# A change to a kernel

A Trainium2 kernel in raw Bass. Each change is traced through the code before it is run; then its result is given, and at the end why.

## The inputs

From the reference program:

~~~python
kernel_name = 'mk_adj_preln_d2_adj_64_445e79'
_drawn_inputs = setup_inputs
def setup_inputs(seed: int = 0):
    np.random.seed(seed)
    _w = jnp.asarray
    def _rec_inputs():
        import jax
        import jax.numpy as jnp
        _gk = jax.random.key(seed)
        x = -0.006082 + 1.001 * jax.random.normal(jax.random.fold_in(_gk, 1), (8192, 64), jnp.float32)
        _w = (1.0 + jnp.arange(8192, dtype=jnp.float32)) ** -0.5
        _w = _w / _w.mean()
        _pij = jnp.clip(0.000488281 * _w[:, None] * _w[None, :], 0.0, 1.0)
        _a = jax.random.uniform(jax.random.fold_in(_gk, 2), (8192, 8192)) < _pij
        adj = _a.astype(jnp.int32)
        return x, adj
    x, adj = _rec_inputs()
    def _L0_gnn_setup():
        import jax, jax.numpy as jnp
        import numpy as np
        ALPHA = 0.2
        NEG_INF = -9000000000000000.0
        key = jax.random.key(seed)
        k1, k2, k3, k4 = jax.random.split(key, 4)
        N, F_IN, F_OUT = (1024, 64, 64)
        h = jax.random.normal(k1, (N, F_IN), dtype=jnp.float32)
        adj = jax.random.randint(k2, (N, N), 0, 2, dtype=jnp.int32)
        lim_W = 1.414 * np.sqrt(6.0 / (F_IN + F_OUT))
        W = jax.random.uniform(k3, (F_IN, F_OUT), minval=-lim_W, maxval=lim_W, dtype=jnp.float32)
        lim_a = 1.414 * np.sqrt(6.0 / (2 * F_OUT + 1))
        a = jax.random.uniform(k4, (2 * F_OUT, 1), minval=-lim_a, maxval=lim_a, dtype=jnp.float32)
        return {'h': h, 'adj': adj, 'W': W, 'a': a}
    _L0_gnn_all = _L0_gnn_setup()
    _L0_gnn_in = {k: v for k, v in _L0_gnn_all.items() if k in ('W', 'a', )}
    del _L0_gnn_all
    def _L1_gnn_setup():
        import jax, jax.numpy as jnp
        import numpy as np
        N = 8192
        F_IN = 64
        F_OUT = 64
        NEG_SLOPE = 0.01
        MASK_FILL = -1000000000000.0
        key = jax.random.key(seed)
        k1, k2, k3, k4 = jax.random.split(key, 4)
        x = jax.random.normal(k1, (N, F_IN), dtype=jnp.float32)
        adj_matrix = jax.random.randint(k2, (N, N), 0, 2, dtype=jnp.int32)
        W = jax.random.normal(k3, (F_IN, F_OUT), dtype=jnp.float32) * (1.0 / np.sqrt(F_IN))
        a = jax.random.normal(k4, (2 * F_IN, 1), dtype=jnp.float32) * (1.0 / np.sqrt(2 * F_IN))
        return {'x': x, 'adj_matrix': adj_matrix, 'W': W, 'a': a}
    _L1_gnn_all = _L1_gnn_setup()
    _L1_gnn_in = {k: v for k, v in _L1_gnn_all.items() if k in ('W', 'a', )}
    del _L1_gnn_all
    return {
        "x": x,
        "adj": adj,
        "L0_gnn_W": _L0_gnn_in["W"],
        "L0_gnn_a": _L0_gnn_in["a"],
        "L1_gnn_W": _L1_gnn_in["W"],
        "L1_gnn_a": _L1_gnn_in["a"],
    }
def setup_inputs(seed=0):
    import zlib
    import numpy as np
    out = dict(_drawn_inputs(seed))
    spreads = {}
    factors = {}
    for name, (base, spread) in spreads.items():
        noise = np.random.default_rng([zlib.crc32(name.encode()), seed]).standard_normal(out[name].shape)
        drawn = base * np.exp(spread * noise) if base else spread * noise
        out[name] = jnp.asarray(drawn.astype(out[name].dtype))
    for name, factor in factors.items():
        out[name] = (out[name] * factor).astype(out[name].dtype)
    return out
~~~

## The kernel

This version passes the check below. Lines that stand in the diff are not repeated here, as marked.

~~~python
# ... lines 1 to 4 stand in the diff
P = 128
BITS = 16
WORDS = P // BITS
CHUNK_BLOCKS = 8
CHUNK = CHUNK_BLOCKS * P
ADJ_SLOTS = 8
EARLY_SLOTS = 4
# ... lines 12 to 17 stand in the diff
TWO_TWICE = 0x4040
ALU = mybir.AluOpType
# ... lines 20 to 25 stand in the diff
U16 = mybir.dt.uint16
U32 = mybir.dt.uint32
def two_layer_graph_attention(nc, x, adj, W0, a0, W1, a1, identity_in, powers_in, out):
    N, F = x.shape
    TILES = N // P
# ... lines 31 to 42 stand in the diff
    x1 = nc.dram_tensor("x_after_layer0", (N, F), F32).ap()
    threshold_dram = [nc.dram_tensor(f"threshold{l}", (BLOCKS, P), F32).ap() for l in range(2)]
    with ExitStack() as ctx:
        def sb(name, shape, dt):
            return ctx.enter_context(nc.sbuf_tensor(name, shape, dt))
        def ps(name, shape, dt=F32):
            return ctx.enter_context(nc.psum_tensor(name, shape, dt))
# ... lines 50 to 56 stand in the diff
        mask = sb("mask", [P, MASK_SLOTS, CHUNK], FP8)
        sign = sb("sign", [P, SIGN_SLOTS, CHUNK], BF16)
        sign_words = sb("sign_words", [P, TW], U16)
        steep_words = sb("steep_words", [P, TW], U16)
        shallow_words = sign_words
        identity = sb("identity", [P, P], F32)
        powers_f = sb("powers_f", [P, WORDS], F32)
        powers = sb("powers", [P, WORDS], BF16)
        s_row = sb("s_row", [P, TILES], F32)
# ... lines 66 to 78 stand in the diff
        cols = small[:, 0:8 * BLOCKS].rearrange("p (a b) -> p a b", a=8)
        sd = small[:, 8 * BLOCKS:10 * BLOCKS].rearrange("p (b t) -> p b t", t=2)
        wT = small[0:F, 10 * BLOCKS:10 * BLOCKS + P]
        dT = small[0:BLOCKS, 10 * BLOCKS + P:10 * BLOCKS + 2 * P]
        spare = sums[:].rearrange("p a b -> p (a b)")
        ones = spare[:, 0:P]
# ... lines 85 to 91 stand in the diff
        feat = [ps(f"feat{h}", [P, 512]) for h in range(2)]
# ... lines 93 to 104 stand in the diff
        wpair_ready = sem("wpair_ready")
        var_ready = sem("var_ready")
        std_ready = sem("std_ready")
        h_ready = sem("h_ready")
        turned = sem("turned")
        hT_ready = sem("hT_ready")
        feat_done = sem("feat_done")
        feat_read = sem("feat_read")
        mean_done = sem("mean_done")
        dmax_ready = sem("dmax_ready")
        dmax_turned = sem("dmax_turned")
        top_ready = sem("top_ready")
        top_spread = sem("top_spread")
        exp_args = sem("exp_args")
        factors_ready = sem("factors_ready")
        thr_ready = sem("thr_ready")
        thr_turned = sem("thr_turned")
        dT_ready = sem("dT_ready")
        values_ready = sem("values_ready")
        mask_ready = sem("mask_ready")
        sign_ready = sem("sign_ready")
        chunk_packed = sem("chunk_packed")
        words_read = sem("words_read")
        split_step = sem("split_step")
        mat_ready = [sem("steep_ready"), sem("shallow_ready")]
        mat_used = [sem("steep_used"), sem("shallow_used")]
        sums_ready = [sem("steep_sums"), sem("shallow_sums")]
        sums_used = sem("sums_used")
        epi = sem("epilogue_step")
        neg_ready = sem("neg_ready")
        exp_ready = sem("exp_ready")
        out_ready = sem("out_ready")
        x_in_loaded = sem("x_in_loaded")
        out_stored = sem("out_stored")
        EPI_STEPS = 7
        block = ctx.enter_context(nc.Block())
        @block.sync
        def _(sp):
            sp.dma_start(identity[:], identity_in).then_inc(consts_in, 16)
            sp.dma_start(powers_f[:], powers_in).then_inc(consts_in, 16)
            def load_adj(k):
                for c in range(CHUNKS):
                    sp.wait_ge(mask_ready, CHUNKS * k + (c - ADJ_SLOTS + 1))
                    sp.dma_start(adj_in[:, c % ADJ_SLOTS, :],
                                 adj[bass.ds(k * P, P), c * CHUNK:(c + 1) * CHUNK]
                                 ).then_inc(adj_loaded[c % ADJ_SLOTS], 16)
            for l, (W, a, _) in enumerate(LAYERS):
                sp.wait_ge(params_free, l + 1)
                for h in range(2):
                    sp.dma_start(w_twice[h * F:(h + 1) * F, :], W).then_inc(params_in, 16)
                    sp.dma_start(wpair[h * F:(h + 1) * F, h, 0:F], W).then_inc(params_in, 16)
                sp.dma_start(a_cols[:], a.rearrange("(t o) u -> o (t u)", t=2),
                             allow_slow_non_contiguous=True).then_inc(params_in, 16)
                if l == 1:
                    sp.wait_ge(out_stored, 16 * TILES)
# ... lines 160 to 170 stand in the diff
                if l == 1:
                    sp.wait_ge(sign_ready, CHUNKS * TILES)
# ... lines 173 to 178 stand in the diff
                                     ).then_inc(adj_loaded[c % ADJ_SLOTS], 16)
                    with sp.Fori(1, TILES) as k:
                        load_adj(k)
        @block.gpsimd
        def _(pool):
            for l in range(2):
                src = x if l == 0 else x1
                dst = x1 if l == 0 else out
                def rows(k, first=False):
                    if not first:
                        pool.wait_ge(out_ready, l * TILES + k)
                    pool.nop(nofuse=True)
                    pool.dma_start(x_in[:], src[bass.ds(k * P, P), :]).then_inc(x_in_loaded, 16)
                    pool.wait_ge(out_ready, l * TILES + k + 1)
                    pool.nop(nofuse=True)
                    pool.dma_start(dst[bass.ds(k * P, P), :], x_out[:]).then_inc(out_stored, 16)
                if l == 1:
                    pool.wait_ge(out_stored, 16 * TILES)
                rows(0, first=(l == 0))
                with pool.Fori(1, TILES) as k:
                    rows(k)
            pool.wait_ge(out_stored, 16 * 2 * TILES)
# ... lines 201 to 206 stand in the diff
                    act.wait_ge(turned, GROUPS * l + g + 1)
                    if g >= 2:
                        act.wait_ge(feat_done, GROUPS * l + g - 1)
                    nc.scalar.copy(hT[:, 2 * (g % 2):2 * (g % 2) + 2, :].rearrange("p a b -> p (a b)")
                                   , turn[g % 2][:, 0:2 * P]).then_inc(hT_ready, 1)
                act.wait_ge(exp_args, l + 1)
                d = sd[:, :, 1]
# ... lines 214 to 223 stand in the diff
                        act.wait_ge(chunk_packed, n - (SIGN_SLOTS - 1))
                    act.nop(nofuse=True)
                    nc.scalar.activation(sign[:, c % SIGN_SLOTS, :], thresholds[:, c * CHUNK:(c + 1) * CHUNK],
                                         ACT.Sign, bias=s_row[:, bass.ds(k, 1)]).then_inc(sign_ready, 1)
                def scaled_sums(k, w):
                    n = l * TILES + k
                    act.wait_ge(mat_used[w], n + 1)
# ... lines 231 to 239 stand in the diff
                def tile(k, first=False, next1=True, next2=True):
                    if not first:
                        scaled_sums(k - 1, 1)
                    for c in range(HALF_CHUNKS, CHUNKS):
                        if next1:
                            signs(k + 1, c)
                        if c == CHUNKS - 2 and not first:
                            negative_exp(k - 1)
                    if next2:
                        signs(k + 2, 0)
                        signs(k + 2, 1)
                    scaled_sums(k, 0)
                    if next2:
                        for c in range(2, HALF_CHUNKS):
                            signs(k + 2, c)
                for c in range(CHUNKS):
                    signs(0, c)
                for c in range(HALF_CHUNKS):
                    signs(1, c)
                tile(0, first=True)
                with act.Fori(1, TILES - 2) as k:
                    tile(k)
                tile(TILES - 2, next2=False)
                tile(TILES - 1, next1=False, next2=False)
                scaled_sums(TILES - 1, 1)
                negative_exp(TILES - 1)
        @block.tensor
# ... lines 267 to 279 stand in the diff
                        b = GROUP * g + 2 * q
                        mm = pe.transpose(turn[g % 2][:, q * P:(q + 1) * P],
                                          hs[:, b:b + 2, :].rearrange("p b f -> p (b f)"), identity[:])
                    mm.then_inc(turned, 1)
                turn_group(0)
                for g in range(GROUPS):
                    if g + 1 < GROUPS:
                        turn_group(g + 1)
                    pe.wait_ge(hT_ready, GROUPS * l + g + 1)
                    if g >= 2:
                        pe.wait_ge(feat_read, GROUPS * l + g - 1)
                    for q in range(2):
                        w = 2 * (F + 2)
# ... lines 293 to 309 stand in the diff
                    if first_in_half and not (l == 0 and isinstance(k, int) and k == 0):
                        pe.wait_ge(words_read, 2 * (l * TILES + k) + half - 1)
                    pe.wait_ge(sign_ready, n + 1)
                    if l == 0:
                        pe.wait_ge(mask_ready, n + 1)
                    pe.nop(nofuse=True)
                    for b in range(CHUNK_BLOCKS):
                        at = (c % HALF_CHUNKS) * CHUNK_BLOCKS + b
                        for kind, tiles, slots in ((0, mask, MASK_SLOTS), (1, sign, SIGN_SLOTS)):
                            if kind == 0 and l == 1:
                                continue
                            mm = pe.matmul(pack[half][:, kind, at * WORDS:(at + 1) * WORDS],
                                           tiles[:, c % slots, b * P:(b + 1) * P], powers[:],
                                           start=True, stop=True)
                    mm.then_inc(chunk_packed, 1)
                def product(k, w, packing):
                    n = l * TILES + k
                    pe.wait_ge(mat_ready[w], n + 1)
                    if not (l == 0 and isinstance(k, int) and k == 0):
# ... lines 329 to 336 stand in the diff
                        if b % MAIN_PER_CHUNK == MAIN_PER_CHUNK - 1 and packing is not None:
                            kk, c0 = packing
                            pack_chunk(kk, c0 + b // MAIN_PER_CHUNK)
                def tile(k, next1=True, next2=True):
                    product(k, 0, (k + 1, HALF_CHUNKS) if next1 else None)
                    product(k, 1, (k + 2, 0) if next2 else None)
                for c in range(CHUNKS):
                    pack_chunk(0, c)
                for c in range(HALF_CHUNKS):
                    pack_chunk(1, c)
                pe.wait_ge(values_ready, l + 1)
                tile(0)
                with pe.Fori(1, TILES - 2) as k:
                    tile(k)
                tile(TILES - 2, next2=False)
                tile(TILES - 1, next1=False, next2=False)
        @block.vector
        def _(dve):
            done = [0]
            def link(ins):
                done[0] += 1
                ins.then_inc(step, 1)
                dve.wait_ge(step, done[0])
            def per_row(col):
                return col.unsqueeze(2).to_broadcast([P, BLOCKS, F])
# ... lines 362 to 391 stand in the diff
                    nc.vector.tensor_copy(xs[:, GROUP * g:GROUP * (g + 1), :], src[:, :, 0:F])
                    nc.vector.tensor_copy(sd[:, GROUP * g:GROUP * (g + 1), :], src[:, :, F:F + 2]
                                          ).then_inc(feat_read, 1)
# ... lines 395 to 407 stand in the diff
                                        ).then_inc(exp_args, 1)
                for v, to in ((d, cols[:, 7, :]), (s, s_row[:])):
                    link(nc.vector.tensor_tensor(cols[:, 0, :], v, v, ALU.mult))
                    link(nc.vector.tensor_scalar(cols[:, 0, :], cols[:, 0, :], NEAR_ZERO ** 2, None, ALU.is_ge))
                    link(nc.vector.tensor_tensor(cols[:, 1, :], v, cols[:, 0, :], ALU.mult))
                    if v is d:
                        link(nc.vector.tensor_scalar(cols[:, 1, :].bitcast(U32), cols[:, 1, :].bitcast(U32),
                                                     1, None, ALU.bitwise_or))
                        link(nc.vector.tensor_scalar(cols[:, 0, :], cols[:, 0, :], -TINY, TINY, ALU.mult, ALU.add))
                        nc.vector.tensor_tensor(to, cols[:, 1, :], cols[:, 0, :], ALU.add).then_inc(thr_ready, 1)
# ... lines 418 to 440 stand in the diff
                    for c in chunks:
                        n = k * CHUNKS + c
                        loads = CHUNKS // ADJ_SLOTS * k + c // ADJ_SLOTS + 1
                        dve.wait_ge(adj_loaded[c % ADJ_SLOTS], 16 * loads)
                        if not (isinstance(k, int) and n < MASK_SLOTS):
                            dve.wait_ge(chunk_packed, n - (MASK_SLOTS - 1))
                        dve.nop(nofuse=True)
                        nc.vector.tensor_scalar(mask[:, c % MASK_SLOTS, :], adj_in[:, c % ADJ_SLOTS, :], 0.0, None,
                                                ALU.is_gt, saturate=False).then_inc(mask_ready, 1)
                def read_words(k, half):
                    n = l * TILES + k
                    dve.wait_ge(chunk_packed, n * CHUNKS + (half + 1) * HALF_CHUNKS)
                    if l == 0:
                        nc.vector.tensor_copy(packed[:, bass.ds(k * TW + half * HW, HW)], pack[half][:, 0, :])
                    if not (l == 0 and isinstance(k, int) and k == 0):
                        dve.wait_ge(mat_ready[1], n)
                    nc.vector.tensor_scalar(sign_words[:, half * HW:(half + 1) * HW], pack[half][:, 1, :],
                                            float(2 ** BITS - 1), 0.5, ALU.add, ALU.mult).then_inc(words_read, 1)
                def split_words(k):
                    n = l * TILES + k
                    if not (l == 0 and isinstance(k, int) and k == 0):
                        dve.wait_ge(mat_ready[0], n)
                    dve.wait_ge(words_read, 2 * n + 2)
                    here = packed[:, bass.ds(k * TW, TW)]
                    nc.vector.tensor_tensor(steep_words[:], here, sign_words[:], ALU.bitwise_and
                                            ).then_inc(split_step, 1)
                    dve.wait_ge(split_step, 2 * n + 1)
                    nc.vector.tensor_tensor(shallow_words[:], here, steep_words[:], ALU.bitwise_xor
                                            ).then_inc(split_step, 1)
                def unpack(k, w):
                    n = l * TILES + k
                    if not (l == 0 and isinstance(k, int) and k == 0):
                        dve.wait_ge(mat_used[w], n)
                    dve.wait_ge(split_step, 2 * n + 1 + w)
                    words = (steep_words, shallow_words)[w][:].rearrange("p (b g) -> p b g", b=BLOCKS)
                    to = work[:, w].bitcast(U16)
                    for b in range(BITS // 2):
                        if b <= 6:
                            shift, op = 6 - b, ALU.logical_shift_left
                        else:
                            shift, op = b - 6, ALU.logical_shift_right
                        ins = nc.vector.tensor_scalar(to[:, :, b * WORDS:(b + 1) * WORDS], words, shift,
                                                      TWO_TWICE, op, ALU.bitwise_and)
                    ins.then_inc(mat_ready[w], 1)
                def epilogue(k, part):
                    n = l * TILES + k
                    at = [0 if part == 0 else 6]
                    def then(ins):
                        at[0] += 1
                        ins.then_inc(epi, 1)
                        dve.wait_ge(epi, n * EPI_STEPS + at[0])
                    if part == 0:
                        if not (l == 0 and isinstance(k, int) and k == 0):
                            dve.wait_ge(epi, n * EPI_STEPS)
# ... lines 495 to 501 stand in the diff
                        den, empty, full, inv = total[:, F:F + 1], e_small[:, 0:1], e_small[:, 1:2], e_small[:, 2:3]
                        then(nc.vector.tensor_scalar(empty, den, 0.0, None, ALU.is_equal))
                        then(nc.vector.tensor_tensor(full, den, empty, ALU.add))
                        then(nc.vector.reciprocal(inv, full))
                        then(nc.vector.tensor_scalar(e_mid[:, 0, :], total[:, 0:F], inv, None, ALU.mult))
                        then(nc.vector.scalar_tensor_tensor(e_mid[:, 0, :], mean_wh[:], empty, e_mid[:, 0, :],
                                                            ALU.mult, ALU.add))
                        nc.vector.tensor_scalar(e_mid[:, 1, :], e_mid[:, 0, :], 0.0, None, ALU.min
                                                ).then_inc(neg_ready, 1)
                        nc.vector.tensor_scalar(e_mid[:, 0, :], e_mid[:, 0, :], 0.0, -1.0, ALU.max, ALU.add
                                                ).then_inc(epi, 1)
                    else:
                        dve.wait_ge(epi, n * EPI_STEPS + 6)
                        dve.wait_ge(exp_ready, n + 1)
                        then(nc.vector.tensor_tensor(e_mid[:, 0, :], e_mid[:, 0, :], e_mid[:, 2, :], ALU.add))
                        dve.wait_ge(x_in_loaded, 16 * (n + 1))
                        if not (l == 0 and isinstance(k, int) and k == 0):
                            dve.wait_ge(out_stored, 16 * n)
                        nc.vector.tensor_tensor(x_out[:], e_mid[:, 0, :], x_in[:], ALU.add).then_inc(out_ready, 1)
                def tile(k, first=False, next1=True, next2=True):
                    H = HALF_CHUNKS
                    if next1:
                        masks(k + 1, H, H + 1)
                    unpack(k, 1)
                    if next1:
                        read_words(k + 1, 0)
                        masks(k + 1, H + 2)
                    if not first:
                        epilogue(k - 1, 0)
                    if next1:
                        masks(k + 1, H + 3)
                    if not first:
                        epilogue(k - 1, 1)
                    if next2:
                        masks(k + 2, 0, 1)
                    if next1:
                        read_words(k + 1, 1)
                        split_words(k + 1)
                        unpack(k + 1, 0)
                    if next2:
                        masks(k + 2, 2, 3)
                dve.wait_ge(thr_stored, 16 * (l + 1))
                masks(0, *range(HALF_CHUNKS))
                masks(0, *range(HALF_CHUNKS, CHUNKS))
                read_words(0, 0)
                masks(1, 0, 1)
                read_words(0, 1)
                split_words(0)
                unpack(0, 0)
                masks(1, *range(2, HALF_CHUNKS))
                tile(0, first=True)
                with dve.Fori(1, TILES - 2) as k:
                    tile(k)
                tile(TILES - 2, next2=False)
                tile(TILES - 1, next1=False, next2=False)
                epilogue(TILES - 1, 0)
                epilogue(TILES - 1, 1)
_INS = ["x", "adj", "L0_gnn_W", "L0_gnn_a", "L1_gnn_W", "L1_gnn_a"]
def kernel(**inputs):
    import concourse.bacc as _bacc
    from concourse import mybir as _mybir
    from concourse.bass_utils import run_bass_kernel_spmd as _run
    nc = _bacc.Bacc("TRN2", target_bir_lowering=False, num_devices=1)
    given = {name: np.ascontiguousarray(inputs[name]) for name in _INS}
    rows = np.arange(P)
    given["identity"] = np.eye(P, dtype=np.float32)
    given["powers"] = np.where((rows[:, None] % BITS) // 2 == np.arange(WORDS)[None, :],
                               2.0 ** (8 * (rows[:, None] % 2) + rows[:, None] // BITS), 0.0).astype(np.float32)
    arrays, args = {}, []
    for name, a in given.items():
        arrays[f"in_{name}"] = a
        args.append(nc.dram_tensor(f"in_{name}", a.shape, _mybir.dt.from_np(a.dtype), kind="ExternalInput").ap())
    n, f = given["x"].shape
    args.append(nc.dram_tensor("out_x", (n, f), _mybir.dt.float32, kind="ExternalOutput").ap())
    two_layer_graph_attention(nc, *args)
    r = _run(nc, [arrays], core_ids=[0])
    return r.results[0]["out_x"]
~~~

## The check

Each version is built for the chip and then run in the instruction-level simulator with its race detector on. The run must end, and the outputs must be finite and agree with the reference within bounds. A version can fail by a data race, a semaphore race, a deadlock, NaN or inf, wrong values, a read of memory that it has not written, or a refusal by the build. The simulator fills memory that was never written with NaN and refuses most reads of bytes that still belong to an earlier tile. The race detector takes semaphore waits and drains, with what follows from them, as order. Queue order serves between TensorE's matmuls and transposes, except in the row-tile case below; on another engine it does not order a compute instruction's write after an earlier compute instruction's read, whatever the distance. It also counts as data races, when nothing orders them, two engines on one PSUM bank and 32-partition quadrant, reads included; two matmuls from different row tiles of one tiling mode into one bank and quadrant; and two Pool instructions in which different Q7 cores both read or both write the same 16 partitions, the cores being counted from each operand's start partition. A wait on an engine's compute instruction covers its earlier compute instructions. Most reads of SBUF or PSUM bytes last written under another tensor's name are refused, padding included.

## Change 1, to the kernel above

~~~diff
--- before.py
+++ after.py
@@ -1,4 +1,5 @@
 from contextlib import ExitStack
+from math import exp
 import numpy as np
 import concourse.bass as bass
 from concourse import mybir
@@ -12,6 +13,8 @@
 MASK_SLOTS = 4
 SIGN_SLOTS = 2
 EPS = 1e-5
+LO = 2.0 ** 11
+TOP = 2.0 ** 14
 SHIFT = 32.0
 TINY = 2.0 ** -61
 NEAR_ZERO = 2.0 ** -60
@@ -20,6 +23,7 @@
 ACT = mybir.ActivationFunctionType
 AX = mybir.AxisListType
 BF16 = mybir.dt.bfloat16
+FP16 = mybir.dt.float16
 FP8 = mybir.dt.float8e4
 F32 = mybir.dt.float32
 I32 = mybir.dt.int32
@@ -31,12 +35,13 @@
     BLOCKS = N // P
     CHUNKS = N // CHUNK
     HALF_CHUNKS = CHUNKS // 2
-    HALF_BLOCKS = BLOCKS // 2
+    HB = BLOCKS // 2
     MAIN_PER_CHUNK = BLOCKS // HALF_CHUNKS
     TW = BLOCKS * WORDS
     HW = TW // 2
     C1 = F + 1
-    COLS = 3 * C1
+    PARTS = (3, 2)
+    COLS = [p * C1 for p in PARTS]
     GROUP = 4
     GROUPS = BLOCKS // GROUP
     LAYERS = ((W0, a0, 0.2), (W1, a1, 0.01))
@@ -50,7 +55,9 @@
         def sem(name):
             return ctx.enter_context(nc.semaphore(name))
         packed = sb("packed_adj", [P, TILES * TW], U16)
-        values = sb("values", [P, 2, BLOCKS, 3, C1], BF16)
+        steep_values = sb("steep_values", [P, BLOCKS, 3, C1], BF16)
+        shallow_values = sb("shallow_values", [P, BLOCKS, 2, C1], FP16)
+        values = [steep_values, shallow_values]
         thresholds = sb("thresholds", [P, N], F32)
         work = sb("work", [P, 2, BLOCKS, P], FP8)
         adj_in = sb("adj_in", [P, ADJ_SLOTS, CHUNK], I32)
@@ -66,13 +73,15 @@
         scale_a = sb("scale_a", [P, TILES], F32)
         scale_c = sb("scale_c", [P, TILES], F32)
         mean_wh = sb("mean_wh", [P, F], F32)
-        sums = sb("sums", [P, 2, COLS], F32)
+        scale_c_lo = sb("scale_c_lo", [P, TILES], F32)
+        sums = sb("sums", [P, sum(PARTS), C1], F32)
         total = sb("total", [P, C1], F32)
         e_small = sb("e_small", [P, 4], F32)
         e_mid = sb("e_mid", [P, 3, F], F32)
         x_in = sb("x_in", [P, F], F32)
         x_out = sb("x_out", [P, F], F32)
         xs = work[:].rearrange("p a b c -> p (a b c)").bitcast(F32).rearrange("p (b f) -> p b f", b=BLOCKS)
+        ts = adj_in[:, 0:EARLY_SLOTS, :].rearrange("p a b -> p (a b)").bitcast(F32).rearrange("p (b f) -> p b f", b=BLOCKS)
         hs = adj_in[:, EARLY_SLOTS:, :].rearrange("p a b -> p (a b)").bitcast(F32).rearrange("p (b f) -> p b f", b=BLOCKS)
         hT = sign[:].rearrange("p a b -> p (a b)").bitcast(F32).rearrange("p (s c) -> p s c", c=P)
         small = mask[:].rearrange("p a b -> p (a b)").bitcast(F32)
@@ -85,7 +94,8 @@
         wpair = spare[:, P:P + 2 * (F + 2)].rearrange("p (a b) -> p a b", a=2)
         w_twice = spare[:, P + 2 * (F + 2):P + 2 * (F + 2) + F]
         a_cols = sb("a_cols", [F, 2], F32)
-        one_col = sb("one_col", [P, 4], F32)
+        one_col = sb("one_col", [P, 8], F32)
+        pair = sb("pair", [2, 2], F32)
         acc = [ps("acc_steep", [P, 512]), ps("acc_shallow", [P, 512])]
         pack = [ps(f"pack{h}", [P, 2, HW]) for h in range(2)]
         turn = [ps(f"turn{h}", [P, 512]) for h in range(2)]
@@ -93,12 +103,19 @@
         consts_in = sem("consts_in")
         params_in = sem("params_in")
         adj_loaded = [sem(f"adj_loaded{i}") for i in range(ADJ_SLOTS)]
-        x_loaded = sem("x_loaded")
+        x_loaded = [sem(f"x_loaded{h}") for h in range(2)]
+        row_squares = sem("row_squares")
+        norm_done = sem("norm_done")
+        norm_ready = sem("norm_ready")
+        centred = sem("centred")
+        squared = sem("squared")
+        thr_rows_ready = sem("thr_rows_ready")
+        scaled = sem("scaled")
+        part_cut = sem("part_cut")
         thr_stored = sem("thr_stored")
         thr_loaded = sem("thr_loaded")
         step = sem("dve_step")
         params_free = sem("params_free")
-        w_ready = sem("w_ready")
         wt_done = sem("wt_done")
         wt_ready = sem("wt_ready")
         wa_done = sem("wa_done")
@@ -160,11 +177,10 @@
                     sp.wait_ge(mat_used[0], TILES)
                     sp.wait_ge(mat_used[1], TILES)
                 src = x if l == 0 else x1
-                sp.dma_start(xs, src.rearrange("(b p) f -> p b f", p=P)).then_inc(x_loaded, 16)
-                if l == 0:
-                    for c in range(EARLY_SLOTS):
-                        sp.dma_start(adj_in[:, c, :], adj[0:P, c * CHUNK:(c + 1) * CHUNK]
-                                     ).then_inc(adj_loaded[c], 16)
+                for h in range(2):
+                    sp.dma_start(xs[:, HB * h:HB * (h + 1), :],
+                                 src.rearrange("(b p) f -> p b f", p=P)[:, HB * h:HB * (h + 1), :]
+                                 ).then_inc(x_loaded[h], 16)
                 sp.wait_ge(dT_ready, l + 1)
                 sp.dma_start(threshold_dram[l], dT).then_inc(thr_stored, 16)
                 sp.wait_ge(thr_stored, 16 * (l + 1))
@@ -173,6 +189,10 @@
                 sp.dma_start(thresholds[:], threshold_dram[l].rearrange("b p -> (b p)").partition_broadcast(P)
                              ).then_inc(thr_loaded, 16)
                 if l == 0:
+                    sp.wait_ge(part_cut, 3)
+                    for c in range(EARLY_SLOTS):
+                        sp.dma_start(adj_in[:, c, :], adj[0:P, c * CHUNK:(c + 1) * CHUNK]
+                                     ).then_inc(adj_loaded[c], 16)
                     sp.wait_ge(values_ready, 1)
                     for c in range(EARLY_SLOTS, CHUNKS):
                         sp.dma_start(adj_in[:, c % ADJ_SLOTS, :], adj[0:P, c * CHUNK:(c + 1) * CHUNK]
@@ -201,6 +221,12 @@
         @block.scalar
         def _(act):
             for l, (_, _, slope) in enumerate(LAYERS):
+                act.wait_ge(norm_done, l + 1)
+                nc.scalar.activation(one_col[:, 4:5], acc[1][:, 2:3], ACT.Sqrt, scale=F / 2.0).then_inc(norm_ready, 1)
+                for h in range(2):
+                    half = slice(HB * h, HB * (h + 1))
+                    act.wait_ge(centred, 2 * l + h + 1)
+                    nc.scalar.activation(hs[:, half, :], xs[:, half, :], ACT.Square).then_inc(squared, 1)
                 act.wait_ge(var_ready, l + 1)
                 nc.scalar.activation(cols[:, 1, :], cols[:, 0, :], ACT.Sqrt).then_inc(std_ready, 1)
                 for g in range(GROUPS):
@@ -214,10 +240,14 @@
                 nc.scalar.activation(cols[:, 2, :], d, ACT.Exp, bias=one_col[:, 1:2], scale=1.0)
                 nc.scalar.activation(cols[:, 3, :], d, ACT.Exp, bias=one_col[:, 2:3], scale=slope)
                 nc.scalar.activation(scale_a[:], cols[:, 4, :], ACT.Exp)
-                nc.scalar.activation(scale_c[:], cols[:, 5, :], ACT.Exp).then_inc(factors_ready, 1)
-                act.wait_ge(factors_ready, l + 1)
+                nc.scalar.activation(cols[:, 5, :], cols[:, 5, :], ACT.Exp).then_inc(factors_ready, 1)
+                for n, (to, src, by) in enumerate((
+                        (shallow_values[:, :, 0, 0:F], ts, 1.0), (steep_values[:, :, 0, 0:F], hs, 1.0),
+                        (shallow_values[:, :, 1, 0:F], ts, LO), (steep_values[:, :, 1, 0:F], hs, 1.0))):
+                    act.wait_ge(scaled, 4 * l + n + 1)
+                    nc.scalar.activation(to, src, ACT.Copy, scale=by).then_inc(part_cut, 1)
+                act.wait_ge(thr_rows_ready, l + 1)
                 act.wait_ge(thr_loaded, 16 * (l + 1))
-                act.wait_ge(values_ready, l + 1)
                 def signs(k, c):
                     n = l * TILES * CHUNKS + k * CHUNKS + c
                     if not (l == 0 and isinstance(k, int) and n < SIGN_SLOTS):
@@ -231,9 +261,14 @@
                     if not (l == 0 and isinstance(k, int) and k == 0):
                         act.wait_ge(sums_used, n)
                     act.nop(nofuse=True)
-                    nc.scalar.activation(sums[:, w, :], acc[w][:, 0:COLS], ACT.Copy,
-                                         scale=(scale_a, scale_c)[w][:, bass.ds(k, 1)]
-                                         ).then_inc(sums_ready[w], 1)
+                    if w == 0:
+                        ins = nc.scalar.activation(sums[:, 0:3, :].rearrange("p t c -> p (t c)"), acc[0][:, 0:COLS[0]],
+                                                   ACT.Copy, scale=scale_a[:, bass.ds(k, 1)])
+                    else:
+                        nc.scalar.activation(sums[:, 3, :], acc[1][:, 0:C1], ACT.Copy, scale=scale_c[:, bass.ds(k, 1)])
+                        ins = nc.scalar.activation(sums[:, 4, :], acc[1][:, C1:2 * C1], ACT.Copy,
+                                                   scale=scale_c_lo[:, bass.ds(k, 1)])
+                    ins.then_inc(sums_ready[w], 1)
                 def negative_exp(k):
                     act.wait_ge(neg_ready, l * TILES + k + 1)
                     nc.scalar.activation(e_mid[:, 2, :], e_mid[:, 1, :], ACT.Exp).then_inc(exp_ready, 1)
@@ -267,13 +302,15 @@
         def _(pe):
             pe.wait_ge(consts_in, 32)
             for l in range(2):
-                pe.wait_ge(w_ready, l + 1)
+                pe.wait_ge(params_in, 16 * 5 * (l + 1))
                 pe.transpose(acc[0][0:F, 0:P], w_twice, identity[:]).then_inc(wt_done, 1)
                 pe.wait_ge(wt_ready, l + 1)
                 pe.matmul(acc[1][:, 0:2], wT, a_cols[:], start=True, stop=True).then_inc(wa_done, 1)
+                pe.wait_ge(row_squares, l + 1)
+                pe.matmul(acc[1][:, 2:3], ones, one_col[:, 4:5], start=True, stop=True).then_inc(norm_done, 1)
                 pe.wait_ge(wpair_ready, l + 1)
-                pe.wait_ge(h_ready, l + 1)
                 def turn_group(g):
+                    pe.wait_ge(h_ready, 2 * l + (g >= GROUPS // 2) + 1)
                     if g >= 2:
                         pe.wait_ge(hT_ready, GROUPS * l + g - 1)
                     for q in range(2):
@@ -293,17 +330,17 @@
                         mm = pe.matmul(feat[g % 2][:, q * w:(q + 1) * w], hT[:, 2 * (g % 2) + q, :],
                                        wpair.rearrange("p a b -> p (a b)"), start=True, stop=True)
                     mm.then_inc(feat_done, 1)
+                pe.wait_ge(dmax_ready, l + 1)
+                pe.transpose(acc[0][0:1, 0:P], one_col[:, 0:1], identity[:]).then_inc(dmax_turned, 1)
+                pe.wait_ge(top_ready, l + 1)
+                pe.matmul(acc[0][:, 0:1], ones[0:1, :], pair[0:1, 0:1], start=True, stop=True
+                          ).then_inc(top_spread, 1)
+                pe.wait_ge(thr_ready, l + 1)
+                pe.transpose(acc[0][0:BLOCKS, 0:P], cols[:, 7, :], identity[:]).then_inc(thr_turned, 1)
                 pe.wait_ge(feat_read, GROUPS * (l + 1))
                 for b in range(BLOCKS):
                     mm = pe.matmul(acc[1][:, 0:F], ones, xs[:, b, :], start=(b == 0), stop=(b == BLOCKS - 1))
                 mm.then_inc(mean_done, 1)
-                pe.wait_ge(dmax_ready, l + 1)
-                pe.transpose(acc[0][0:1, 0:P], one_col[:, 0:1], identity[:]).then_inc(dmax_turned, 1)
-                pe.wait_ge(top_ready, l + 1)
-                pe.matmul(acc[0][:, 0:1], ones[0:1, :], one_col[0:1, 3:4], start=True, stop=True
-                          ).then_inc(top_spread, 1)
-                pe.wait_ge(thr_ready, l + 1)
-                pe.transpose(acc[0][0:BLOCKS, 0:P], cols[:, 7, :], identity[:]).then_inc(thr_turned, 1)
                 def pack_chunk(k, c):
                     n = l * TILES * CHUNKS + k * CHUNKS + c
                     half, first_in_half = c // HALF_CHUNKS, c % HALF_CHUNKS == 0
@@ -329,8 +366,8 @@
                         pe.wait_ge(sums_ready[w], n)
                     pe.nop(nofuse=True)
                     for b in range(BLOCKS):
-                        mm = pe.matmul(acc[w][:, 0:COLS], work[:, w, b, :],
-                                       values[:, w, b, :, :].rearrange("p t c -> p (t c)"),
+                        mm = pe.matmul(acc[w][:, 0:COLS[w]], work[:, w, b, :],
+                                       values[w][:, b, :, :].rearrange("p t c -> p (t c)"),
                                        start=(b == 0), stop=(b == BLOCKS - 1))
                         if b == BLOCKS - 1:
                             mm.then_inc(mat_used[w], 1)
@@ -362,30 +399,39 @@
             for l, (_, _, slope) in enumerate(LAYERS):
                 nc.vector.memset(ones, 1.0)
                 nc.vector.memset(wpair, 0.0).then_inc(params_free, 1)
-                dve.wait_ge(x_loaded, 16 * (l + 1))
-                link(nc.vector.tensor_reduce(cols[:, 0, :], xs, AX.X, ALU.add))
-                link(nc.vector.tensor_scalar(cols[:, 1, :], cols[:, 0, :], 1.0 / F, None, ALU.mult))
-                link(nc.vector.tensor_tensor(xs, xs, per_row(cols[:, 1, :]), ALU.subtract))
-                link(nc.vector.tensor_tensor(hs, xs, xs, ALU.mult))
-                link(nc.vector.tensor_reduce(cols[:, 2, :], hs, AX.X, ALU.add))
+                if l == 0:
+                    dve.wait_ge(consts_in, 32)
+                    link(nc.vector.tensor_copy(powers[:], powers_f[:]))
+                dve.wait_ge(params_in, 16 * 5 * (l + 1))
+                link(nc.vector.tensor_tensor(total[:, 0:F], w_twice, w_twice, ALU.mult))
+                nc.vector.tensor_reduce(one_col[:, 4:5], total[:, 0:F], AX.X, ALU.add).then_inc(row_squares, 1)
+                dve.wait_ge(wt_done, l + 1)
+                nc.vector.tensor_copy(wT, acc[0][0:F, 0:P]).then_inc(wt_ready, 1)
+                dve.wait_ge(wa_done, l + 1)
+                dve.wait_ge(norm_ready, l + 1)
+                for h in range(2):
+                    ins = nc.vector.tensor_copy(wpair[h * F:(h + 1) * F, h, F:F + 2],
+                                                acc[1][h * F:(h + 1) * F, 0:2])
+                ins.then_inc(wpair_ready, 1)
+                halves = [slice(HB * h, HB * (h + 1)) for h in range(2)]
+                def half_row(i, h):
+                    return cols[:, i, halves[h]].unsqueeze(2).to_broadcast([P, HB, F])
+                for h in range(2):
+                    dve.wait_ge(x_loaded[h], 16 * (l + 1))
+                    link(nc.vector.tensor_reduce(cols[:, 0, halves[h]], xs[:, halves[h], :], AX.X, ALU.add))
+                    link(nc.vector.tensor_scalar(cols[:, 1, halves[h]], cols[:, 0, halves[h]], 1.0 / F, None, ALU.mult))
+                    nc.vector.tensor_tensor(xs[:, halves[h], :], xs[:, halves[h], :], half_row(1, h), ALU.subtract
+                                            ).then_inc(centred, 1)
+                for h in range(2):
+                    dve.wait_ge(squared, 2 * l + h + 1)
+                    link(nc.vector.tensor_reduce(cols[:, 2, halves[h]], hs[:, halves[h], :], AX.X, ALU.add))
                 nc.vector.tensor_scalar(cols[:, 0, :], cols[:, 2, :], 1.0 / F, EPS, ALU.mult, ALU.add
                                         ).then_inc(var_ready, 1)
                 dve.wait_ge(std_ready, l + 1)
                 link(nc.vector.reciprocal(cols[:, 2, :], cols[:, 1, :]))
-                nc.vector.scalar_tensor_tensor(hs, xs, 0.0, per_row(cols[:, 2, :]), ALU.max, ALU.mult
-                                               ).then_inc(h_ready, 1)
-                if l == 0:
-                    dve.wait_ge(consts_in, 32)
-                    link(nc.vector.tensor_copy(powers[:], powers_f[:]))
-                dve.wait_ge(params_in, 16 * 5 * (l + 1))
-                nc.vector.memset(one_col[:, 3:4], 0.0).then_inc(w_ready, 1)
-                dve.wait_ge(wt_done, l + 1)
-                nc.vector.tensor_copy(wT, acc[0][0:F, 0:P]).then_inc(wt_ready, 1)
-                dve.wait_ge(wa_done, l + 1)
                 for h in range(2):
-                    ins = nc.vector.tensor_copy(wpair[h * F:(h + 1) * F, h, F:F + 2],
-                                                acc[1][h * F:(h + 1) * F, 0:2])
-                ins.then_inc(wpair_ready, 1)
+                    nc.vector.scalar_tensor_tensor(hs[:, halves[h], :], xs[:, halves[h], :], 0.0, half_row(2, h),
+                                                   ALU.max, ALU.mult).then_inc(h_ready, 1)
                 for g in range(GROUPS):
                     dve.wait_ge(feat_done, GROUPS * l + g + 1)
                     src = feat[g % 2][:, 0:GROUP * (F + 2)].rearrange("p (b c) -> p b c", b=GROUP)
@@ -395,13 +441,15 @@
                 dve.wait_ge(feat_read, GROUPS * (l + 1))
                 s, d = sd[:, :, 0], sd[:, :, 1]
                 nc.vector.tensor_reduce(one_col[:, 0:1], d, AX.X, ALU.max).then_inc(dmax_ready, 1)
-                dve.wait_ge(mean_done, l + 1)
-                nc.vector.tensor_scalar(mean_wh[:], acc[1][:, 0:F], 1.0 / N, None, ALU.mult)
+                dve.wait_ge(norm_ready, l + 1)
+                link(nc.vector.tensor_scalar(one_col[:, 3:4], one_col[:, 4:5], 1.0, None, ALU.max))
+                link(nc.vector.reciprocal(one_col[:, 6:7], one_col[:, 3:4]))
+                link(nc.vector.tensor_scalar(one_col[:, 7:8], one_col[:, 6:7], TOP, None, ALU.mult))
                 dve.wait_ge(dmax_turned, l + 1)
-                nc.vector.tensor_reduce(one_col[0:1, 3:4], acc[0][0:1, 0:P], AX.X, ALU.max).then_inc(top_ready, 1)
+                nc.vector.tensor_reduce(pair[0:1, 0:1], acc[0][0:1, 0:P], AX.X, ALU.max).then_inc(top_ready, 1)
                 dve.wait_ge(top_spread, l + 1)
                 link(nc.vector.tensor_scalar(one_col[:, 1:2], acc[0][:, 0:1], -1.0, SHIFT, ALU.mult, ALU.add))
-                link(nc.vector.tensor_scalar(one_col[:, 2:3], one_col[:, 1:2], slope, None, ALU.mult))
+                link(nc.vector.tensor_scalar(one_col[:, 2:3], acc[0][:, 0:1], -slope, None, ALU.mult))
                 link(nc.vector.tensor_scalar(cols[:, 6, :], s, one_col[:, 1:2], 1.0 - slope, ALU.subtract, ALU.mult))
                 nc.vector.tensor_scalar(cols[:, 4, :], cols[:, 6, :], 0.0, None, ALU.min)
                 nc.vector.tensor_scalar(cols[:, 5, :], cols[:, 6, :], -1.0, 0.0, ALU.mult, ALU.min
@@ -418,23 +466,35 @@
                         dve.wait_ge(thr_turned, l + 1)
                         nc.vector.tensor_copy(dT, acc[0][0:BLOCKS, 0:P]).then_inc(dT_ready, 1)
                     else:
-                        link(nc.vector.tensor_scalar(to.bitcast(U32), cols[:, 1, :].bitcast(U32),
-                                                     1, 1, ALU.logical_shift_right, ALU.logical_shift_left))
+                        nc.vector.tensor_scalar(to.bitcast(U32), cols[:, 1, :].bitcast(U32), 1, 1,
+                                                ALU.logical_shift_right, ALU.logical_shift_left
+                                                ).then_inc(thr_rows_ready, 1)
                 dve.wait_ge(factors_ready, l + 1)
-                for w in range(2):
-                    f = cols[:, 2 + w, :]
-                    rest = cols[:, 6, :]
-                    v = values[:, w]
-                    link(nc.vector.tensor_tensor(hs, xs, per_row(f), ALU.mult))
-                    link(nc.vector.tensor_copy(v[:, :, 0, 0:F], hs))
-                    link(nc.vector.tensor_tensor(hs, hs, v[:, :, 0, 0:F], ALU.subtract))
-                    link(nc.vector.tensor_copy(v[:, :, 1, 0:F], hs))
-                    link(nc.vector.tensor_tensor(v[:, :, 2, 0:F], hs, v[:, :, 1, 0:F], ALU.subtract))
-                    link(nc.vector.tensor_copy(v[:, :, 0, F], f))
-                    link(nc.vector.tensor_tensor(rest, f, v[:, :, 0, F], ALU.subtract))
-                    link(nc.vector.tensor_copy(v[:, :, 1, F], rest))
-                    link(nc.vector.tensor_tensor(v[:, :, 2, F], rest, v[:, :, 1, F], ALU.subtract))
-                nc.vector.memset(one_col[:, 0:1], 0.0).then_inc(values_ready, 1)
+                steep_f, shallow_f, rest = cols[:, 2, :], cols[:, 3, :], cols[:, 6, :]
+                link(nc.vector.tensor_scalar(shallow_f, shallow_f, one_col[:, 7:8], None, ALU.mult))
+                nc.vector.tensor_tensor(ts, xs, per_row(shallow_f), ALU.mult).then_inc(scaled, 1)
+                nc.vector.tensor_tensor(hs, xs, per_row(steep_f), ALU.mult).then_inc(scaled, 1)
+                link(nc.vector.tensor_scalar(scale_c[:], cols[:, 5, :], one_col[:, 3:4], exp(slope * SHIFT) / TOP,
+                                             ALU.mult, ALU.mult))
+                nc.vector.tensor_scalar(scale_c_lo[:], scale_c[:], 1.0 / LO, None, ALU.mult)
+                v = shallow_values[:, :, :, F]
+                link(nc.vector.tensor_copy(v[:, :, 0], shallow_f))
+                link(nc.vector.tensor_tensor(rest, shallow_f, v[:, :, 0], ALU.subtract))
+                nc.vector.tensor_scalar(v[:, :, 1], rest, LO, None, ALU.mult)
+                dve.wait_ge(part_cut, 4 * l + 1)
+                nc.vector.tensor_tensor(ts, ts, shallow_values[:, :, 0, 0:F], ALU.subtract).then_inc(scaled, 1)
+                dve.wait_ge(part_cut, 4 * l + 2)
+                nc.vector.tensor_tensor(hs, hs, steep_values[:, :, 0, 0:F], ALU.subtract).then_inc(scaled, 1)
+                v, rest = steep_values[:, :, :, F], cols[:, 7, :]
+                link(nc.vector.tensor_copy(v[:, :, 0], steep_f))
+                link(nc.vector.tensor_tensor(rest, steep_f, v[:, :, 0], ALU.subtract))
+                link(nc.vector.tensor_copy(v[:, :, 1], rest))
+                link(nc.vector.tensor_tensor(v[:, :, 2], rest, v[:, :, 1], ALU.subtract))
+                dve.wait_ge(mean_done, l + 1)
+                link(nc.vector.tensor_scalar(mean_wh[:], acc[1][:, 0:F], 1.0 / N, None, ALU.mult))
+                dve.wait_ge(part_cut, 4 * l + 4)
+                nc.vector.tensor_tensor(steep_values[:, :, 2, 0:F], hs, steep_values[:, :, 1, 0:F], ALU.subtract
+                                        ).then_inc(values_ready, 1)
                 def masks(k, *chunks):
                     if l == 1:
                         return
@@ -495,7 +555,7 @@
                             dve.wait_ge(out_ready, n)
                         dve.wait_ge(sums_ready[0], n + 1)
                         dve.wait_ge(sums_ready[1], n + 1)
-                        ins = nc.vector.tensor_reduce(total[:], sums[:].rearrange("p w (t c) -> p c (w t)", t=3),
+                        ins = nc.vector.tensor_reduce(total[:], sums[:].rearrange("p t c -> p c t"),
                                                       AX.X, ALU.add)
                         ins.then_inc(sums_used, 1)
                         dve.wait_ge(sums_used, n + 1)
~~~

### Trace

1. The diff, in order.
- Constants: adds `exp`, `LO` = 2048, `TOP` = 16384, `FP16`; `COLS` becomes the list [195, 130]; `HB` = 32.
- `values` splits into bf16 `steep_values` [P,64,3,65] and fp16 `shallow_values` [P,64,2,65]. `scale_c_lo`, `pair`, an 8-column `one_col` and a 5-part `sums` appear, and `ts` views `adj_in` slots 0 to 3.
- Semaphores: two `x_loaded`, plus `norm_*`, `centred`, `squared`, `scaled`, `part_cut`, `thr_rows_ready`; `w_ready` goes.
- SP: x loads in halves; early adj loads wait for `part_cut` 3.
- ACT: a norm square root, squares, four part copies, a `scaled_sums` with two shallow activations; the `values_ready` wait is removed.
- PE: norm matmul, `h_ready` per half, mean moved after the threshold work, widths per kind.
- DVE: parameter work moved first, norm factors, new cutting sequence, five-part reduction.

2. Space and views. The old `values` took 2·64·3·65·2 = 49920 bytes; the new pair takes 24960 + 16640 = 41600. `sums` holds 5·65 = 325 floats; the spare views end at 128 + 132 + 64 = 324, so `w_twice` fits. `ts` is 4·1024 = 4096 = 64·64 floats, as is `hs` on slots 4 to 7.

3. Does dropping `w_ready` let PE transpose into `acc[0]` or read parameters too early? PE waits `params_in` 80·(l+1). Five DMAs of 16 give exactly 80 a layer. Layer 1's loads wait for `params_free` 2, which DVE gives after `epilogue(TILES - 1, ...)`, hence after both last `sums_ready`. The bank is free then. `identity` is covered by `consts_in` 32.

4. Norm path. DVE squares `w_twice` into `total` under `link`, reduces into `one_col[:, 4:5]` and raises `row_squares`. PE waits for it and reads `ones`, memset earlier on DVE and covered. It writes `acc[1][:, 2:3]`. This `start=True` clears the bank's bits but not the `wa` data in columns 0:2; the Trainium skill's PSUM page says only bits are cleared, and nothing accumulates there later. ACT reads the bank after `norm_done`; DVE reads columns 0:2 only after `norm_ready`. PE touches `acc[1]` next at the mean, after `feat_read`. No two engines meet in the bank. The K = 64 and K = 128 matmuls both start at row 0 and are not two row tiles of one mode.

5. `one_col[:, 4:5]` is overwritten by ACT after PE's read (`norm_done`); DVE reads it after `norm_ready`. Column 3 follows from it by a linked max, columns 6 and 7 by linked steps. `pair[0:1, 0:1]` is written by the DVE max before `top_ready`, so PE's read is of written bytes.

6. Halves. DVE waits `x_loaded[h]`, centres `xs`, raises `centred` 2l+1, 2l+2. ACT squares into `hs` and raises `squared`. For l = 1, do these ACT writes hit adj data still read by masks? `centred` 3 comes after every layer 0 mask on DVE, so a wait on it covers them. DVE reduces under `link`, then overwrites `hs`. `cols[:, 1]` is rewritten by ACT only after `var_ready`, later than both subtractions.

7. Groups 0 to 7 need `h_ready` 2l+1 and groups 8 to 15 need 2l+2; group 7 ends at block 31, so the halves agree. The feature copy into `xs` follows `feat_done` of the same group, which follows that half's `h_ready`; DVE's read of `xs` is finished.

8. Could the reordered PE section deadlock? DVE raises `dmax_ready` without needing the mean, waits `dmax_turned`, `top_spread`, `thr_turned`, and waits `mean_done` only after all of them. PE issues them in that order. `acc[0]` is read by linked DVE steps before `thr_ready`, so the transpose into it is ordered. ACT's norm wait at the layer start depends only on params, DVE and PE. This closes without a cycle.

9. Cutting, with l = 0 values. DVE: ts product (`scaled` 1), hs product (2). ACT copies ts to shallow part 0 (`part_cut` 1), hs to steep part 0 (2). DVE waits 1, subtracts in ts (`scaled` 3); waits 2, subtracts in hs (4). ACT copies ts·2048 (`part_cut` 3) and hs (4). DVE waits 4 and writes steep part 2. For l = 1 the counts are 5 to 8. Each in-place write follows ACT's read; each DVE read of its own write goes through ACT's increment.

10. Is every value byte written? Shallow columns 0:64 of parts 0 and 1 by ACT, column 64 of both by DVE; steep parts 0 and 1 by ACT, part 2 by DVE, column 64 of all three by DVE. The increment on `values_ready` comes after `part_cut` 4, so PE is covered for ACT's writes too, and for the unlinked `scale_c_lo`, which ACT reads after `mat_used[1]`.

11. Early adj loads overwrite ts after `part_cut` 3, which is ACT's last ts read; DVE's last ts access precedes `scaled` 3. Late slots wait for `values_ready` 1, after the last hs read. `masks` overwrites `cols` in `mask`: the last cols read is a linked steep step, and ACT's reads ended before `factors_ready`. `dT` is protected by `thr_stored`.

12. Removed wait on ACT. Do early `signs` harm `hT`? PE read the last hT before its last `feat_done`; DVE's `scaled` increments follow that. `s_row` is covered by `thr_rows_ready`, thresholds by `thr_loaded`. At l = 1, n = 512 waits `chunk_packed` 511, already reached. PE may pack before values are ready, but writes only the `pack` banks, guarded by `words_read` 127 and 128.

13. `work` holds xs. `unpack` follows `mean_done` and linked steps after both products, so neither PE's mean nor DVE's products still read it.

14. Numbers. w_twice sums 2‖W‖²; times 32 and rooted gives 8‖W‖. A normalised, rectified row has length at most 8, so |xs| ≤ 8‖W‖. Shallow factor exp(slope(d−dmax)) ≤ 1, times 16384/max(norm, 1): hi stays ≤ 16384, below fp16's maximum. The residue is at most about 4, times 2048 about 8192. Two parts hold about 22 bits. The undo is norm·exp(slope·32)/16384 in `scale_c`, with 1/2048 for the low part; dropping `SHIFT` from the shallow exponent is exactly restored. The steep path keeps its three parts.

15. Sums. ACT writes parts 0 to 2, then 3 and 4 with the increment on the last; earlier ones are covered. `p t c -> p c t` reduces five parts. At l = 1 the memset of `ones` follows DVE's wait on the last `sums_used`.

16. Legality. fp8 stationary with fp16 moving replaces fp8 with bf16; the Trainium skill does not say that this mix is barred. Widths 195 and 130 fit one bank. ACT and DVE outputs into fp16 are in SBUF.

17. Weighing: nothing found is certain or possible as a fault. The riskiest access is the early adj DMA over `ts`, closed by `sp.wait_ge(part_cut, 3)`. What remains is the mixed operand types and some unseen lines. The version is expected to pass.

Verdict before the run: it passes the check (chance of passing: 85 in 100).

### Result

The version passed the check.

## Why change 1 passed

A near version failed with a data race:

~~~text
PsumBankConflict: PSUM bank conflict (core 0): Activation READ(acc_shallow) and the earlier DVE READ(acc_shallow) both use PSUM bank 1, partitions 0-31, and nothing orders them: the earlier instruction is DVE instruction #9 and engine Activation is only synchronized with DVE instructions through #8.
Prior Instruction I-3270 : DVE TensorCopy wait:S[norm_done]>=1 out=[dt.float32@sums_set+192:[[325, 64], [1, 2]]] in=[dt.float32@acc_shallow_set:[[512, 64], [1, 2]]] 
[cut]
~~~

From that version to this one (the hunks that bear on the fault; 6 others are left out):

~~~diff
--- before.py
+++ after.py
@@ -417,5 +409,5 @@
                 nc.vector.tensor_copy(wT, acc[0][0:F, 0:P]).then_inc(wt_ready, 1)
                 dve.wait_ge(wa_done, l + 1)
-                dve.wait_ge(norm_done, l + 1)
+                dve.wait_ge(norm_ready, l + 1)
                 for h in range(2):
                     ins = nc.vector.tensor_copy(wpair[h * F:(h + 1) * F, h, F:F + 2],
~~~

The easiest place to break is PSUM tensor `acc[1]` early in each layer. After the norm matmul raises `norm_done`, ACT reads `acc[1][:, 2:3]` for the square root, and DVE needs `acc[1][h * F:(h + 1) * F, 0:2]` for `wpair`. The columns differ, but the bank and quadrants are the same. The rule, stated both by the check and by the Trainium skill's PSUM page, is that two engines may not be unordered there, reads included.

The line that closes it is `dve.wait_ge(norm_ready, l + 1)`. The ACT square root itself raises `norm_ready`, so DVE's copies start after ACT's read completes.

The near version had `dve.wait_ge(norm_done, l + 1)` there, so PE released ACT and DVE together. The message names the DVE TensorCopy waiting on `norm_done`, reading 64 partitions by 2 columns of acc_shallow: the `h = 0` copy. The Activation instruction is not printed; it is likely the `ACT.Sqrt` read.

Elsewhere in the part cutting, `part_cut` and `scaled` alternate ACT copies with DVE's in-place subtractions, and `sp.wait_ge(part_cut, 3)` holds the early adjacency loads off `ts`.

The trace in hindsight. The forecast was right. Step 4 decided it: "DVE reads columns 0:2 only after `norm_ready`" is exactly the order the near version lacked. The last step nevertheless named the DMA over `ts` as riskiest, where `sp.wait_ge(part_cut, 3)` does close the access. Step 16 rested on a guess about fp8 stationary with fp16 moving; the result settles that the build and simulator accept it, and its behaviour on a chip is not run. The numeric margins of step 14 also agree with the values passing.

To carry over. When a change puts a second result in a PSUM bank and a different engine reads it, check that the two readers are ordered with each other, not merely that each waits for the matmul; disjoint columns do not help.
